# A change to a kernel

A Trainium2 kernel in raw Bass. Each change is traced through the code before it is run; then its result is given, and at the end why.

## The inputs

From the reference program:

~~~python
kernel_name = 'mk_conv_preact_d2_conv_nchw128_r2_985831'
~~~

The reference program's inputs, by name, type and shape:

~~~text
x: float32 [16, 64, 64, 64]
L0_conv_w_in: float32 [128, 64]
L0_conv_b_in: float32 [128]
L0_conv_kg_w1: float32 [128, 128]
L0_conv_kg_b1: float32 [128]
L0_conv_kg_w2: float32 [1152, 128]
L0_conv_kg_b2: float32 [1152]
L0_conv_w_out: float32 [64, 128]
L0_conv_b_out: float32 [64]
L1_conv_w_off: float32 [18, 64, 3, 3]
L1_conv_b_off: float32 [18]
L1_conv_w_mask: float32 [9, 64, 3, 3]
L1_conv_b_mask: float32 [9]
L1_conv_w_def: float32 [64, 64, 3, 3]
L1_conv_w_1x1: float32 [64, 91, 1, 1]
L1_conv_b_1x1: float32 [64]
L1_conv_bn_gamma: float32 [64]
L1_conv_bn_beta: float32 [64]
L1_conv_bn_mean: float32 [64]
L1_conv_bn_var: float32 [64]
~~~

## The kernel

This version passes the check below. Parts that the changes do not touch are left out, as marked.

~~~python
from contextlib import ExitStack
import concourse.bass as bass
from concourse import mybir
F32 = mybir.dt.float32
I32 = mybir.dt.int32
ALU = mybir.AluOpType
ACT = mybir.ActivationFunctionType
B, C, H, W = 16, 64, 64, 64
HID = 2 * C
PIX = H * W
KK = 9
CH = 512
NCH = PIX // CH
ROWS = CH // W
TILES = CH // 128
NT = PIX // 128
PW = W + 2
TR = H + 1
REC = 2 * C
OM = 41
MROW = 32
# ... lines 22 to 39 left out
    for units, step in plan:
# ... lines 41 to 49 left out
MEAN, VAR, POOL, UNITS, KERN = 400, 401, 402, 403, 404
MATH_STEPS = 17
REC_SLOT = 32 * NCH // 2
def build(nc, ins, out):
# ... lines 54 to 57 left out
    with ExitStack() as ctx:
# ... lines 59 to 62 left out
        def sem(name):
            return ctx.enter_context(nc.semaphore(name))
        ident = sb("ident", [128, 128])
        pair2 = sb("pair2", [128, 128])
        grid = sb("grid", [128, NT, 2 * KK])
        base = sb("base", [128, B])
        w_in = sb("w_in", [128, HID])
        w_out = sb("w_out", [HID, 2 * C])
        kg_w1 = sb("kg_w1", [HID, HID])
        kg_w2 = sb("kg_w2", [HID, KK, HID])
# ... lines 73 to 76 left out
        b_1x1 = sb("b_1x1", [C, 1])
        kg_b2 = sb("kg_b2", [HID, KK])
        w_tap = sb("w_tap", [128, KK, C])
        eps_c = sb("eps_c", [128, 1])
        half_c = sb("half_c", [128, 1])
        one_c = sb("one_c", [128, 1])
        half_bom = sb("half_bom", [OM, 1])
        bn_scale = sb("bn_scale", [C, 1])
        bn_shift = sb("bn_shift", [C, 1])
        bn_tmp = sb("bn_tmp", [C, 1])
        stat0 = sb("stat0", [128, NCH, 6])
        aggr0 = sb("aggr0", [128, 2])
        dev0 = sb("dev0", [128, 1])
        sq0 = sb("sq0", [128, 1])
        std0 = sb("std0", [128, 1])
        pooled = sb("pooled", [128, 1])
        hcx = sb("hcx", [128, 1])
# ... lines 94 to 97 left out
        mr0 = sb("mr0", [128, 2])
        kb = sb("kb", [128, KK])
        diag = sb("diag", [128, PE_TAPS, 128])
        yc = sb("yc", [128, 2, CH])
        uc = sb("uc", [128, 2, CH])
# ... lines 103 to 115 left out
        px = sb("px", [128, NT, OM])
        pt = sb("pt", [128, NT, 2 * KK])
        fl = sb("fl", [128, NT, 2 * KK])
        w0 = sb("w0", [128, NT, 2 * KK])
        ti = sb("ti", [128, NT, 2 * KK], I32)
        cat = sb("cat", [128, 2, PIX])
        idx = sb("idx", [128, 2 * NCH, KK, TILES], I32)
        wgt = sb("wgt", [128, 2 * NCH, KK, TILES, 4])
        w_def = wgt[:, :, :, :, :].rearrange("p g k t d -> p (g k t d)")[0:C, 0:KK * HID].rearrange("p (k o) -> p k o", k=KK)
        ixu = sb("ixu", [128, KK, TILES], I32)
# ... lines 126 to 131 stand in the diff
        yo_ps = ps("yo_ps")
        tr_ps = ps("tr_ps")
        om_ps = ps("om_ps")
        ms_ps = ps("ms_ps")
        weights_in = sem("weights_in")
        cleared = sem("cleared")
        border_out = sem("border_out")
        set_chain = sem("set_chain")
        set_dve, set_pe, set_act = sem("set_dve"), sem("set_pe"), sem("set_act")
        tick_pe, tick_act, tick_dve, tick_pool = sem("tick_pe"), sem("tick_act"), sem("tick_dve"), sem("tick_pool")
        x_in = [sem("x_in_lower"), sem("x_in_upper")]
        x_stat_done, kernel_dve, kernel_pe, kernel_act = sem("x_stat_done"), sem("kernel_dve"), sem("kernel_pe"), sem("kernel_act")
        n0_done, xh_mm, xh_done = sem("n0_done"), sem("xh_mm"), sem("xh_done")
        conv, taps_mm = sem("conv"), sem("taps_mm")
        clip, mished = sem("clip"), sem("mished")
        exp_done, ln_done, tanh_done = sem("exp_done"), sem("ln_done"), sem("tanh_done")
        yo_mm, x1_done, st_done = sem("yo_mm"), sem("x1_done"), sem("st_done")
        gn_dve, gn_pe, gn_act = sem("gn_dve"), sem("gn_pe"), sem("gn_act")
        np_done = sem("np_done")
        stg_done, tr_mm, rec_done = sem("stg_done"), sem("tr_mm"), sem("rec_done")
        rec_out = [sem("rec_out0"), sem("rec_out1")]
# ... lines 153 to 159 stand in the diff
        zs_done, th_done, mul_done, oc_done, oc_out = (sem("zs_done"), sem("th_done"), sem("mul_done"),
                                                       sem("oc_done"), sem("oc_out"))
        tick = {"pe": tick_pe, "act": tick_act, "dve": tick_dve, "pool": tick_pool}
        def held(eng, who, s, v):
            eng.wait_ge(s, v)
            eng.sem_inc(tick[who], 1)
        WEIGHTS = {
# ... lines 167 to 171 left out
        }
        ALL_WEIGHTS = 16 * len(WEIGHTS)
        b_in, kg_b1, b_out = vec[:, 0:1], vec[:, 1:2], vec[:, 2:3]
        b_om, gamma, beta = vec[0:OM, 3:4], vec[0:C, 4:5], vec[0:C, 5:6]
        bn_mean, bn_var = vec[0:C, 6:7], vec[0:C, 7:8]
        def span(c):
            return bass.ds(c * CH, CH)
        def inner(buf, lo, hi, r0, c0):
            return buf[lo:hi, bass.ds(r0, ROWS), c0:c0 + W]
        block = ctx.enter_context(nc.Block())
        @block.sync
        def _(sp):
            sp.sem_inc(rec_out[0], 32)
            sp.sem_inc(rec_out[1], 32)
            sp.sem_inc(last_out, 16)
            sp.sem_inc(oc_out, 16)
            def load_x(n, h):
                if not isinstance(n, int) or n > 0:
                    sp.wait_ge(x_in[h], n * 16)
                sp.dma_start(xb[C * h:C * h + C, n % 2, :], x[n, :, :] if isinstance(n, int) else x[bass.ds(n, 1), :, :].rearrange("o c p -> (o c) p")).then_inc(x_in[h], 16)
            def store_last(n):
                sp.wait_ge(last_rec, n + 1)
                sp.dma_start(table[bass.ds((n % 2) * TR + H, 1), 1:1 + W, :].rearrange("o x d -> (o x) d"), rec_l[:, :]).then_inc(last_out, 16)
# ... lines 195 to 249 left out
        def _(pool):
# ... lines 251 to 254 left out
            def image(b):
# ... lines 256 to 258 left out
                with pool.Fori(0, NCH) as g:
                    for k in range(KK):
                        held(pool, "pool", ixu_done, (b * NCH + g) * KK + (k + 1))
                        for t in range(TILES):
                            pool.indirect_dma_start(gat[:, k, t * 2 * REC:(t + 1) * 2 * REC], None, table_rows,
                                                    bass.IndirectOffsetOnAxis(ixu[:, k, t:t + 1], 0)).then_inc(gathered[k], 16)
# ... lines 265 to 267 left out
        def _(pe):
            pe.sem_inc(xh_mm, 2)
            pe.sem_inc(yo_mm, 2)
            pe.sem_inc(tr_mm, 2)
            pe.sem_inc(px_mm, 2)
            pe.sem_inc(z_mm, 3)
            pe.wait_ge(weights_in, ALL_WEIGHTS)
            for k in range(KK):
                m = pe.matmul(tap_ps[k // 8][:, (k % 8) * C:(k % 8 + 1) * C], w_def[:, k, :], w_1x1a[:, :], start=True, stop=True)
            m.then_inc(set_pe, 1)
            pe.wait_ge(set_dve, 1)
            def x_mean(n):
                pe.wait_ge(kernel_dve, n * KERNEL_STEPS + 1)
                pe.matmul(ms_ps[:, MEAN:MEAN + 1], pair2[C:, :], aggr0[C:, 0:1], start=True, stop=True).then_inc(kernel_pe, 1)
            def x_var(n):
                pe.wait_ge(kernel_dve, n * KERNEL_STEPS + 4)
                pe.matmul(ms_ps[:, VAR:VAR + 1], pair2[C:, :], sq0[C:, :], start=True, stop=True).then_inc(kernel_pe, 1)
            def x_norm(n):
                pe.wait_ge(kernel_dve, n * KERNEL_STEPS + 6)
                pe.matmul(ms_ps[:, POOL:POOL + 1], w_in[C:, :], dev0[C:, :], start=True, stop=True).then_inc(kernel_pe, 1)
            def hidden_units(n):
                pe.wait_ge(kernel_act, n * 3 + 2)
                pe.matmul(ms_ps[:, UNITS:UNITS + 1], kg_w1[:, :], pooled[:, :], start=True, stop=True).then_inc(kernel_pe, 1)
            def kernels(n):
                pe.wait_ge(kernel_act, n * 3 + 3)
                for k in range(KK):
                    m = pe.matmul(ms_ps[:, KERN + k:KERN + k + 1], kg_w2[:, k, :], hcx[:, :], start=True, stop=True)
                m.then_inc(kernel_pe, 1)
            def hidden(n, s):
                held(pe, "pe", x1_done, n * NCH + 1)
                held(pe, "pe", rec_done, n * NCH + 1)
                held(pe, "pe", om_act, n * NCH + 2)
                for j in range(2):
                    q = n * NCH + s * 2 + j
                    pe.wait_ge(n0_done, q + 2)
                    held(pe, "pe", xh_done, q + 1)
                    pe.matmul((xh_ps, yo_ps)[j][:, :], w_in[C:, :], n0[C:, j, :], start=True, stop=True).then_inc(xh_mm, 1)
            def taps(n, s, j):
                held(pe, "pe", xh_done, n * NCH + (NCH + 2))
                held(pe, "pe", kernel_dve, n * KERNEL_STEPS + KERNEL_STEPS)
                held(pe, "pe", conv, (n * NCH + s * 2) * CONV_STEPS + 1)
                for k in range(PE_TAPS):
# ... lines 310 to 321 stand in the diff
            def group_var(n):
                pe.wait_ge(gn_dve, n * GN_STEPS + 4)
                pe.matmul(ms_ps[:, 1:2], pair2[:, :], sq1[:, :], start=True, stop=True).then_inc(gn_pe, 1)
            def last_row(n):
                held(pe, "pe", last_stg, n + 1)
                pe.transpose(ms_ps[0:W, 128:128 + REC], stg_l[:, :], ident[:, :]).then_inc(last_mm, 1)
                held(pe, "pe", last_rec, n + 1)
            def to_table(n, s):
                q0 = n * NCH + s * 2
                for j in range(2):
                    pe.wait_ge(stg_done, q0 + (j + 1))
                    pe.wait_ge(rec_done, q0 + 1)
                    for t in range(TILES):
                        m = pe.transpose((tr_ps, xh_ps)[j][:, t * 128:(t + 1) * 128], stg[:, j, t * 128:(t + 1) * 128], ident[:, :])
                    m.then_inc(tr_mm, 1)
            def offsets(n, c, j):
                held(pe, "pe", om_act, n * NCH + c + 1)
                for i in range(6):
                    m = pe.matmul((om_ps, yo_ps)[j][0:OM, :], w_om[:, i, :], inner(np1, 0, 128, c * ROWS + 2 * (i // 3), i % 3),
                                  start=(i == 0), stop=(i == 5))
                m.then_inc(om_mm, 1)
# ... lines 343 to 369 left out
            x_mean(0)
            x_var(0)
            x_norm(0)
            hidden_units(0)
# ... lines 374 to 391 stand in the diff
                         "last_row": lambda b, g, i: last_row(b + 1), "to_table": lambda b, g, i: to_table(b + 1, i),
                         "offsets": lambda b, g, i: offsets(b + 1, i, i % 2), "to_pixels": lambda b, g, i: to_pixels(b + 1, i)} if more else {}
                if further:
                    steps["hidden"] = lambda b, g, i: hidden(b + 2, i)
# ... lines 396 to 399 left out
                    steps["kernels"] = lambda b, g, i: kernels(b + 2)
                group(b, 0, PLAN_FIRST, sample, steps)
                with pe.Fori(1, 4) as g:
                    group(b, g, PLAN_BLOCK0, sample, steps)
# ... lines 404 to 414 stand in the diff
                image(b, True, True)
            image(B - 2, True, False)
            image(B - 1, False, False)
        @block.scalar
        def _(act):
            act.sem_inc(xh_done, 2)
            act.sem_inc(px_done, 1)
            act.sem_inc(tap_done, 2)
            act.sem_inc(zs_done, 1)
            act.sem_inc(rec_done, 1)
            act.sem_inc(om_act, 2)
            act.wait_ge(weights_in, ALL_WEIGHTS)
            act.wait_ge(cleared, 6)
            act.activation(bn_tmp[:, :], bn_var, ACT.Sqrt, bias=eps_c[0:C, :]).then_inc(set_act, 1)
            def x_var(n):
                act.wait_ge(kernel_pe, n * 5 + 2)
                act.activation(std0[:, :], ms_ps[:, VAR:VAR + 1], ACT.Sqrt, bias=eps_c[:, :]).then_inc(kernel_act, 1)
            def x_norm(n):
                act.wait_ge(kernel_pe, n * 5 + 3)
                act.activation(pooled[:, :], ms_ps[:, POOL:POOL + 1], ACT.Identity, bias=b_in).then_inc(kernel_act, 1)
            def hidden_units(n):
                act.wait_ge(kernel_pe, n * 5 + 4)
                act.activation(hcx[:, :], ms_ps[:, UNITS:UNITS + 1], ACT.Relu, bias=kg_b1).then_inc(kernel_act, 1)
            def hidden(n, s):
                held(act, "act", conv, n * (NCH * CONV_STEPS) + 1)
                for j in range(2):
# ... lines 441 to 458 stand in the diff
            def last_row(n):
                act.wait_ge(np_done, n * 2 + 2)
                act.activation(stg_l[:, :], np1[:, H, 1:1 + W], ACT.Copy).then_inc(last_stg, 1)
                act.wait_ge(last_mm, n + 1)
                act.wait_ge(last_out, n * 16 + 16)
                act.activation(rec_l[:, :], ms_ps[0:W, 128:128 + REC], ACT.Copy).then_inc(last_rec, 1)
            def stage(n, s):
                for j in range(2):
                    held(act, "act", tr_mm, n * NCH + s * 2 + (j + 1))
                    act.activation(stg[:, j, :].rearrange("p (r w) -> p r w", r=ROWS), inner(np1, 0, 128, (s * 2 + j) * ROWS, 1), ACT.Copy).then_inc(stg_done, 1)
            def to_table(n, s):
                for j in range(2):
                    act.wait_ge(tr_mm, n * NCH + s * 2 + (j + 3))
                    act.wait_ge(rec_out[j], (n * (NCH // 2) + s) * 32 + 32)
                    act.activation(rec[:, j, :, :].rearrange("p t d -> p (t d)"), (tr_ps, xh_ps)[j][:, :], ACT.Copy).then_inc(rec_done, 1)
            def offsets(n, c, j):
                q = n * NCH + c
                bank = (om_ps, yo_ps)[j]
                act.wait_ge(om_mm, q + 1)
                act.wait_ge(px_mm, q + 1)
                act.activation(omc[0:MROW, j, :], bank[0:MROW, :], ACT.Identity, bias=b_om[0:MROW, :])
                act.activation(omc[MROW:OM, j, :], bank[MROW:OM, :], ACT.Tanh, bias=half_bom[MROW:OM, :], scale=0.5).then_inc(om_act, 1)
                act.wait_ge(om_act, q + 3)
                act.activation(omc[MROW:OM, j, :], omc[MROW:OM, j, :], ACT.Identity, bias=half_c[MROW:OM, :], scale=0.5).then_inc(om_done, 1)
            def to_pixels(n, s):
                q0 = n * NCH + s * 2
                held(act, "act", om_done, q0 + 2)
                act.activation(cat[0:OM, n % 2, bass.ds(s * (2 * CH), 2 * CH)], omc[:, :, :].rearrange("p j c -> p (j c)"), ACT.Copy).then_inc(cat_done, 2)
                held(act, "act", px_mm, q0 + 4)
                act.activation(px[:, bass.ds(s * (2 * TILES), 2 * TILES), :],
                               ms_ps[:, 0:2 * TILES * OM].rearrange("p (t o) -> p t o", o=OM), ACT.Copy).then_inc(px_done, 2)
            def sample(b, g, lo=0, hi=KK, indices=1):
# ... lines 491 to 494 left out
                for k in range(lo, hi):
# ... lines 496 to 498 left out
                    if indices:
                        act.activation(ixu[:, k, :], idx[:, bass.ds((q + 1) % (2 * NCH), 1), k, :].rearrange("p o t -> p (o t)"), ACT.Copy).then_inc(ixu_done, 1)
# ... lines 501 to 504 left out
                act.activation(zs[:, :], z_ps[0:C, :], ACT.Identity, bias=bn_shift[:, :], scale=bn_scale[:, :]).then_inc(zs_done, 1)
                act.wait_ge(zs_done, q + 2)
                act.activation(th[:, :], zs[:, :], ACT.Tanh, scale=0.5).then_inc(th_done, 1)
# ... lines 508 to 510 left out
                sample(b, g, lo, hi, 0)
            x_var(0)
            x_norm(0)
# ... lines 514 to 535 stand in the diff
                         "stage": lambda b, g, i: stage(b + 1, i), "to_table": lambda b, g, i: to_table(b + 1, i),
                         "offsets": lambda b, g, i: offsets(b + 1, i, i % 2), "to_pixels": lambda b, g, i: to_pixels(b + 1, i)} if more else {}
                if further:
                    steps["hidden"] = lambda b, g, i: hidden(b + 2, i)
                    steps["x_var"] = lambda b, g, i: x_var(b + 2)
                    steps["x_norm"] = lambda b, g, i: x_norm(b + 2)
                    steps["hidden_units"] = lambda b, g, i: hidden_units(b + 2)
                group(b, 0, PLAN_FIRST, sample, steps)
                with act.Fori(1, 4) as g:
                    group(b, g, PLAN_BLOCK0, sample, steps)
# ... lines 546 to 554 stand in the diff
                image(b, True, True)
            image(B - 2, True, False)
            image(B - 1, False, False)
        @block.vector
        def _(dve):
            dve.sem_inc(x1_done, 1)
            dve.sem_inc(oc_done, 1)
            dve.sem_inc(conv, 1)
            dve.sem_inc(n0_done, 1)
# ... lines 564 to 588 stand in the diff
                    held(dve, "dve", xh_mm, q + 1)
                    dve.tensor_scalar(n0[C:, j, :], xb[C:, n % 2, span(s * 2 + j)], mr0[C:, 0:1], mr0[C:, 1:2],
                                      ALU.subtract, ALU.mult).then_inc(n0_done, 1)
            def x_stats(n, s):
                held(dve, "dve", x_in[1], n * 16 + 16)
                for j in range(2):
                    dve.bn_stats(stat0[C:, bass.ds(s * 2 + j, 1), :].rearrange("p o s -> p (o s)"), xb[C:, n % 2, span(s * 2 + j)]).then_inc(x_stat_done, 1)
            def x_mean(n):
                held(dve, "dve", x_stat_done, n * NCH + NCH)
                dve.bn_aggr(aggr0[C:, :], stat0[C:, :, :].rearrange("p c s -> p (c s)")).then_inc(kernel_dve, 1)
            def x_var(n):
                done = n * KERNEL_STEPS
                dve.wait_ge(kernel_pe, n * 5 + 1)
                dve.tensor_copy(mr0[C:, 0:1], ms_ps[C:, MEAN:MEAN + 1]).then_inc(kernel_dve, 1)
                dve.tensor_tensor(dev0[C:, :], aggr0[C:, 0:1], ms_ps[C:, MEAN:MEAN + 1], ALU.subtract).then_inc(kernel_dve, 1)
                dve.wait_ge(kernel_dve, done + 3)
                dve.scalar_tensor_tensor(sq0[C:, :], dev0[C:, :], dev0[C:, :], aggr0[C:, 1:2], ALU.mult, ALU.add).then_inc(kernel_dve, 1)
            def x_norm(n):
                done = n * KERNEL_STEPS
                dve.wait_ge(kernel_act, n * 3 + 1)
                dve.reciprocal(mr0[C:, 1:2], std0[C:, :]).then_inc(kernel_dve, 1)
                held(dve, "dve", kernel_dve, done + 5)
                dve.tensor_tensor(dev0[C:, :], dev0[C:, :], mr0[C:, 1:2], ALU.mult).then_inc(kernel_dve, 1)
            def kernels(n):
                done = n * KERNEL_STEPS
                dve.wait_ge(kernel_pe, n * 5 + 5)
                dve.tensor_tensor(kb[:, :], ms_ps[:, KERN:KERN + KK], kg_b2[:, :], ALU.add).then_inc(kernel_dve, 1)
# ... lines 616 to 628 stand in the diff
                            so_far = (tr_ps, om_ps)[j][:, :].rearrange("p (r w) -> p r w", r=ROWS)
                        else:
                            dve.wait_ge(conv, q0 * CONV_STEPS + (2 * (k - PE_TAPS) + j))
                            so_far = acc
                        dve.scalar_tensor_tensor(acc, src, kb[:, k:k + 1], so_far, ALU.mult, ALU.add).then_inc(conv, 1)
# ... lines 634 to 646 stand in the diff
                    q = n * NCH + s * 2 + j
                    own = xb[:, n % 2, span(s * 2 + j)]
                    held(dve, "dve", yo_mm, q + 3)
                    dve.scalar_tensor_tensor(own, (xh_ps, yo_ps)[j][:, :], b_out, own, ALU.add, ALU.add).then_inc(x1_done, 1)
                    held(dve, "dve", x1_done, q + 2)
                    dve.bn_stats(stat1[:, bass.ds(s * 2 + j, 1), :].rearrange("p o s -> p (o s)"), own).then_inc(st_done, 1)
# ... lines 653 to 655 left out
            def group_var(n):
                dve.wait_ge(gn_pe, n * 2 + 1)
                dve.tensor_copy(gmean1[:, :], ms_ps[:, 0:1]).then_inc(gn_dve, 1)
                dve.tensor_tensor(dev1[:, :], aggr1[:, 0:1], ms_ps[:, 0:1], ALU.subtract).then_inc(gn_dve, 1)
                dve.wait_ge(gn_dve, n * GN_STEPS + 3)
                dve.scalar_tensor_tensor(sq1[:, :], dev1[:, :], dev1[:, :], aggr1[:, 1:2], ALU.mult, ALU.add).then_inc(gn_dve, 1)
            def normalise(n, half):
                if half == 0:
                    dve.wait_ge(gn_act, n + 1)
                    dve.reciprocal(rstd1[:, :], std1[:, :]).then_inc(gn_dve, 1)
                    held(dve, "dve", gn_dve, n * GN_STEPS + 5)
                lo, r0 = half * C, 1 - half
# ... lines 668 to 703 stand in the diff
                    held(dve, "dve", math, b * MATH_STEPS + MATH_STEPS)
                for k in range(lo, hi):
                    patch = gat[:, k, :].rearrange("p (n c) -> p n c", c=C)
                    wk = wgt[:, bass.ds(q % (2 * NCH), 1), k, :, :].rearrange("p o t d -> p (o t d)")
                    dve.wait_ge(gathered[k], q * (16 * TILES) + 16 * TILES)
                    dve.tensor_tensor(patch, patch, wk.unsqueeze(2).to_broadcast([128, TILES * 4, C]), ALU.mult).then_inc(scaled, 1)
            def finish(b, g):
                q = b * NCH + g
                dve.wait_ge(th_done, q + 1)
                dve.scalar_tensor_tensor(th[:, :], th[:, :], 1.0, zs[:, :], ALU.add, ALU.mult).then_inc(mul_done, 1)
                dve.wait_ge(mul_done, q + 1)
                held(dve, "dve", oc_out, q * 16 + 16)
                dve.scalar_tensor_tensor(oc[:, :], th[:, :], 0.5, xb[0:C, b % 2, span(g)], ALU.mult, ALU.add).then_inc(oc_done, 1)
# ... lines 717 to 732 stand in the diff
            for half in range(2):
# ... lines 734 to 741 stand in the diff
                         "residual": lambda b, g, i: residual(b + 1, g), "group_mean": lambda b, g, i: group_mean(b + 1),
                         "group_var": lambda b, g, i: group_var(b + 1), "normalise": lambda b, g, i: normalise(b + 1, i),
                         "points": lambda b, g, i: points(b + 1, i)} if more else {}
# ... lines 745 to 753 left out
                with dve.Fori(1, 4) as g:
                    group(b, g, PLAN_BLOCK0, sample, steps)
                group(b, 4, PLAN_NORM, sample, steps)
# ... lines 757 to 767 stand in the diff
            image(B - 2, True, False)
            image(B - 1, False, False)
def kernel(**inputs):
# ... lines 771 to 781 left out
    grid = np.zeros((128, NT, 2 * KK), np.float32)
# ... lines 783 to 786 left out
    arrays["w_in"] = np.ascontiguousarray(np.tile(get("L0_conv_w_in").T, (2, 1)))
    arrays["w_out"] = np.tile(get("L0_conv_w_out").T, (1, 2))
# ... lines 789 to 824 left out
~~~

## The check

Each version is built for the chip and then run in the instruction-level simulator with its race detector on. The run must end, and the outputs must be finite and agree with the reference within bounds. A version can fail by a data race, a semaphore race, a deadlock, NaN or inf, wrong values, a read of memory that it has not written, or a refusal by the build. The simulator fills memory that was never written with NaN and refuses most reads of bytes that still belong to an earlier tile.

## Change 1, to the kernel above

~~~diff
--- before.py
+++ after.py
@@ -126,6 +126,7 @@
         gat = sb("gat", [128, KK, TILES * 2 * REC])
         val = sb("val", [128, 3, CH])
         oc = sb("oc", [C, CH])
+        work = [(yc, uc), tuple(gat[:, i, :].rearrange("p (j c) -> p j c", j=2) for i in range(2))]
         tap_ps = [ps("tap_ps0"), ps("tap_ps1")]
         z_ps = ps("z_ps")
         xh_ps = ps("xh_ps")
@@ -153,7 +154,7 @@
         last_stg, last_mm, last_rec, last_out = sem("last_stg"), sem("last_mm"), sem("last_rec"), sem("last_out")
         om_mm, om_act, om_done, cat_done = sem("om_mm"), sem("om_act"), sem("om_done"), sem("cat_done")
         px_mm, px_done = sem("px_mm"), sem("px_done")
-        math = sem("math")
+        math, first_math = sem("math"), sem("first_math")
         ixu_done = sem("ixu_done")
         gathered = [sem(f"gathered{k}") for k in range(KK)]
         scaled, tap_mm, tap_done, z_mm = sem("scaled"), sem("tap_mm"), sem("tap_done"), sem("z_mm")
@@ -310,12 +311,12 @@
                     m = pe.matmul((tr_ps, om_ps)[j][:, :], diag[:, k, :], inner(xh, 0, 128, (s * 2 + j) * ROWS + k // 3, k % 3),
                                   start=(k == 0), stop=(k == PE_TAPS - 1))
                 m.then_inc(taps_mm, 1)
-            def project(n, s):
+            def project(n, s, buf=0):
                 for j in range(2):
                     q = n * NCH + s * 2 + j
                     pe.wait_ge(mished, q + 1)
                     pe.wait_ge(x1_done, n * NCH + s * 2 + 1)
-                    pe.matmul((xh_ps, yo_ps)[j][:, :], w_out[:, :], uc[:, j, :], start=True, stop=True).then_inc(yo_mm, 1)
+                    pe.matmul((xh_ps, yo_ps)[j][:, :], w_out[:, :], work[buf][1][:, j, :], start=True, stop=True).then_inc(yo_mm, 1)
             def group_mean(n):
                 pe.wait_ge(gn_dve, n * GN_STEPS + 1)
                 pe.matmul(ms_ps[:, 0:1], pair2[:, :], aggr1[:, 0:1], start=True, stop=True).then_inc(gn_pe, 1)
@@ -374,18 +375,32 @@
             kernels(0)
             for s in range(NCH // 2):
                 hidden(0, s)
-            with pe.Fori(0, NCH // 2) as s:
-                for j in range(2):
-                    taps(0, s, j)
-                project(0, s)
+            for s in range(NCH // 2 + 1):
+                for j in range(2):
+                    if s < NCH // 2:
+                        taps(0, s, j)
+                if s > 0:
+                    project(0, s - 1, (s - 1) % 2)
             group_mean(0)
             group_var(0)
             last_row(0)
-            with pe.Fori(0, NCH // 2) as s:
-                to_table(0, s)
-                offsets(0, s * 2, 0)
-                offsets(0, s * 2 + 1, 1)
+            to_table(0, 0)
+            for s in range(NCH // 2):
+                for j in range(2):
+                    offsets(0, s * 2 + j, j)
+                if s == 0:
+                    to_table(0, 1)
                 to_pixels(0, s)
+                if s == 0:
+                    to_table(0, 2)
+                    to_table(0, 3)
+                    x_mean(1)
+                if s == 1:
+                    x_var(1)
+                if s == 2:
+                    x_norm(1)
+                    hidden_units(1)
+                    kernels(1)
             def image(b, more, further):
                 steps = {"taps": lambda b, g, i: taps(b + 1, g, i), "project": lambda b, g, i: project(b + 1, g),
                          "group_mean": lambda b, g, i: group_mean(b + 1), "group_var": lambda b, g, i: group_var(b + 1),
@@ -404,11 +419,6 @@
                 group(b, 4, PLAN_NORM, sample, steps)
                 for i in range(3):
                     group(b, 5 + i, PLAN_PREPARE[i], sample, steps)
-            x_mean(1)
-            x_var(1)
-            x_norm(1)
-            hidden_units(1)
-            kernels(1)
             for s in range(NCH // 2):
                 hidden(1, s)
             with pe.Fori(0, B - 2) as b:
@@ -441,18 +451,21 @@
                     held(act, "act", xh_mm, n * NCH + s * 2 + (j + 3))
                     act.activation(inner(xh, 0, 128, (s * 2 + j) * ROWS + 1, 1), (xh_ps, yo_ps)[j][:, :].rearrange("p (r w) -> p r w", r=ROWS),
                                    ACT.Identity, bias=b_in).then_inc(xh_done, 1)
-            def exp(n, s):
+            def exp(n, s, buf=0):
+                u = work[buf][1]
                 for j in range(2):
                     act.wait_ge(clip, n * NCH + s * 2 + (j + 1))
-                    act.activation(uc[:, j, :], uc[:, j, :], ACT.Exp).then_inc(exp_done, 1)
-            def ln(n, s):
+                    act.activation(u[:, j, :], u[:, j, :], ACT.Exp).then_inc(exp_done, 1)
+            def ln(n, s, buf=0):
+                u = work[buf][1]
                 for j in range(2):
                     act.wait_ge(exp_done, n * NCH + s * 2 + (j + 1))
-                    act.activation(uc[:, j, :], uc[:, j, :], ACT.Ln, bias=one_c[:, :]).then_inc(ln_done, 1)
-            def tanh(n, s):
+                    act.activation(u[:, j, :], u[:, j, :], ACT.Ln, bias=one_c[:, :]).then_inc(ln_done, 1)
+            def tanh(n, s, buf=0):
+                u = work[buf][1]
                 for j in range(2):
                     act.wait_ge(ln_done, n * NCH + s * 2 + (j + 1))
-                    act.activation(uc[:, j, :], uc[:, j, :], ACT.Tanh).then_inc(tanh_done, 1)
+                    act.activation(u[:, j, :], u[:, j, :], ACT.Tanh).then_inc(tanh_done, 1)
             def group_var(n):
                 act.wait_ge(gn_pe, n * 2 + 2)
                 act.activation(std1[:, :], ms_ps[:, 1:2], ACT.Sqrt, bias=eps_c[:, :]).then_inc(gn_act, 1)
@@ -514,22 +527,35 @@
             hidden_units(0)
             for s in range(NCH // 2):
                 hidden(0, s)
-            with act.Fori(0, NCH // 2) as s:
-                exp(0, s)
-                ln(0, s)
-                tanh(0, s)
+            for s in range(NCH // 2):
+                exp(0, s, s % 2)
+                ln(0, s, s % 2)
+                tanh(0, s, s % 2)
             act.wait_ge(set_dve, 2)
             group_var(0)
             last_row(0)
-            with act.Fori(0, NCH // 2) as s:
-                stage(0, s)
-                to_table(0, s)
-                offsets(0, s * 2, 0)
-                offsets(0, s * 2 + 1, 1)
+            stage(0, 0)
+            to_table(0, 0)
+            for s in range(NCH // 2):
+                if s == 0:
+                    stage(0, 1)
+                for j in range(2):
+                    offsets(0, s * 2 + j, j)
+                if s == 0:
+                    to_table(0, 1)
                 to_pixels(0, s)
-            act.wait_ge(math, MATH_STEPS)
-            for k in range(KK):
-                act.activation(ixu[:, k, :], idx[:, 0, k, :], ACT.Copy).then_inc(ixu_done, 1)
+                if s == 0:
+                    for i in (2, 3):
+                        stage(0, i)
+                        to_table(0, i)
+                    act.wait_ge(first_math, MATH_STEPS)
+                    for k in range(KK):
+                        act.activation(ixu[:, k, :], idx[:, 0, k, :], ACT.Copy).then_inc(ixu_done, 1)
+                if s == 1:
+                    x_var(1)
+                if s == 2:
+                    x_norm(1)
+                    hidden_units(1)
             def image(b, more, further):
                 steps = {"exp": lambda b, g, i: exp(b + 1, g), "ln": lambda b, g, i: ln(b + 1, g), "tanh": lambda b, g, i: tanh(b + 1, g),
                          "group_var": lambda b, g, i: group_var(b + 1), "last_row": lambda b, g, i: last_row(b + 1),
@@ -546,9 +572,6 @@
                 group(b, 4, PLAN_NORM, sample, steps)
                 for i in range(3):
                     group(b, 5 + i, PLAN_PREPARE[i], (sample, sample, sample_last if more else sample_end)[i], steps)
-            x_var(1)
-            x_norm(1)
-            hidden_units(1)
             for s in range(NCH // 2):
                 hidden(1, s)
             with act.Fori(0, B - 2) as b:
@@ -564,25 +587,6 @@
             dve.memset(eps_c[:, :], EPS).then_inc(cleared, 1)
             dve.memset(half_c[:, :], 0.5).then_inc(cleared, 1)
             dve.memset(one_c[:, :], 1.0).then_inc(cleared, 1)
-            step = [0]
-            chain = set_chain
-            def then(inst):
-                step[0] += 1
-                inst.then_inc(chain, 1)
-                dve.wait_ge(chain, step[0])
-            dve.wait_ge(weights_in, ALL_WEIGHTS)
-            dve.wait_ge(set_pe, 1)
-            then(dve.tensor_copy(w_tap[:, 0:8, :].rearrange("p k c -> p (k c)"), tap_ps[0][:, :]))
-            then(dve.tensor_copy(w_tap[:, 8, :], tap_ps[1][:, 0:C]))
-            dve.sem_inc(set_dve, 1)
-            dve.wait_ge(set_act, 1)
-            then(dve.reciprocal(bn_scale[:, :], bn_tmp[:, :]))
-            then(dve.tensor_tensor(bn_scale[:, :], bn_scale[:, :], gamma, ALU.mult))
-            then(dve.tensor_tensor(bn_shift[:, :], b_1x1[:, :], bn_mean, ALU.subtract))
-            then(dve.tensor_tensor(bn_shift[:, :], bn_shift[:, :], bn_scale[:, :], ALU.mult))
-            then(dve.tensor_tensor(bn_shift[:, :], bn_shift[:, :], beta, ALU.add))
-            then(dve.tensor_scalar(half_bom[:, :], b_om, 0.5, None, ALU.mult))
-            dve.sem_inc(set_dve, 1)
             def hidden(n, s):
                 for j in range(2):
                     q = n * NCH + s * 2 + j
@@ -616,13 +620,13 @@
                 held(dve, "dve", kernel_dve, done + 7)
                 for k in range(PE_TAPS):
                     dve.tensor_scalar(diag[:, k, :], ident[:, :], kb[:, k:k + 1], None, ALU.mult).then_inc(kernel_dve, 1)
-            def convolve(n, s, row):
+            def convolve(n, s, row, buf=0):
                 if row == 1:
                     held(dve, "dve", xh_done, n * NCH + (NCH + 2))
                 q0 = n * NCH + s * 2
                 for k in range(3 * row, 3 * row + 3):
                     for j in range(2):
-                        acc = yc[:, j, :].rearrange("p (r w) -> p r w", r=ROWS)
+                        acc = work[buf][0][:, j, :].rearrange("p (r w) -> p r w", r=ROWS)
                         src = inner(xh, 0, 128, (s * 2 + j) * ROWS + k // 3, k % 3)
                         if k == PE_TAPS:
                             dve.wait_ge(taps_mm, q0 + (j + 1))
@@ -634,13 +638,16 @@
                 if row < 2:
                     return
                 for j in range(2):
-                    dve.wait_ge(yo_mm, q0 + (j + 1))
+                    if not isinstance(n, int) or n > 0:
+                        dve.wait_ge(yo_mm, q0 + (j + 1))
+                    elif s > 1:
+                        dve.wait_ge(yo_mm, q0 + (j - 1))
                     dve.wait_ge(conv, q0 * CONV_STEPS + (2 * CONV_STEPS + j))
-                    dve.tensor_scalar(uc[:, j, :], yc[:, j, :], 20.0, None, ALU.min).then_inc(clip, 1)
-            def project(n, s):
+                    dve.tensor_scalar(work[buf][1][:, j, :], work[buf][0][:, j, :], 20.0, None, ALU.min).then_inc(clip, 1)
+            def project(n, s, buf=0):
                 for j in range(2):
                     dve.wait_ge(tanh_done, n * NCH + s * 2 + (j + 1))
-                    dve.tensor_tensor(uc[:, j, :], uc[:, j, :], yc[:, j, :], ALU.mult).then_inc(mished, 1)
+                    dve.tensor_tensor(work[buf][1][:, j, :], work[buf][1][:, j, :], work[buf][0][:, j, :], ALU.mult).then_inc(mished, 1)
             def residual(n, s):
                 held(dve, "dve", x_in[0], n * 16 + 16)
                 for j in range(2):
@@ -668,36 +675,42 @@
                 dve.tensor_scalar(np1[lo:lo + C, r0:r0 + H, 1:1 + W],
                                   xb[lo:lo + C, n % 2, :].rearrange("p (r w) -> p r w", r=H),
                                   gmean1[lo:lo + C, :], rstd1[lo:lo + C, :], ALU.subtract, ALU.mult).then_inc(np_done, 1)
-            def points(n, part):
+            def points_of(n, part, counter, before, g0, groups):
                 def then(i, inst):
-                    inst.then_inc(math, 1)
-                    held(dve, "dve", math, n * MATH_STEPS + i)
-                slots = bass.ds((n % 2) * NCH, NCH)
+                    inst.then_inc(counter, 1)
+                    held(dve, "dve", counter, before + i)
+                slots = bass.ds((n % 2) * NCH + g0, groups)
+                tiles = bass.ds(g0 * TILES, groups * TILES)
                 if part == 0:
-                    held(dve, "dve", px_done, n * NCH + (NCH + 1))
-                    then(1, dve.tensor_tensor(pt[:, :, :], px[:, :, 0:2 * KK], grid[:, :, :], ALU.add))
-                    then(2, dve.tensor_scalar(pt[:, :, :], pt[:, :, :], -1.0, float(H), ALU.max, ALU.min))
-                    then(3, dve.tensor_copy(ti[:, :, :], pt[:, :, :]))
-                    then(4, dve.tensor_copy(fl[:, :, :], ti[:, :, :]))
-                    then(5, dve.tensor_tensor(w0[:, :, :], fl[:, :, :], pt[:, :, :], ALU.is_gt))
-                    then(6, dve.tensor_tensor(fl[:, :, :], fl[:, :, :], w0[:, :, :], ALU.subtract))
+                    held(dve, "dve", px_done, n * NCH + (g0 + groups + 1))
+                    then(1, dve.tensor_tensor(pt[:, tiles, :], px[:, tiles, 0:2 * KK], grid[:, tiles, :], ALU.add))
+                    then(2, dve.tensor_scalar(pt[:, tiles, :], pt[:, tiles, :], -1.0, float(H), ALU.max, ALU.min))
+                    then(3, dve.tensor_copy(ti[:, tiles, :], pt[:, tiles, :]))
+                    then(4, dve.tensor_copy(fl[:, tiles, :], ti[:, tiles, :]))
+                    then(5, dve.tensor_tensor(w0[:, tiles, :], fl[:, tiles, :], pt[:, tiles, :], ALU.is_gt))
+                    then(6, dve.tensor_tensor(fl[:, tiles, :], fl[:, tiles, :], w0[:, tiles, :], ALU.subtract))
                 if part == 1:
-                    then(7, dve.tensor_scalar(fl[:, :, :], fl[:, :, :], float(H - 1), None, ALU.min))
-                    then(8, dve.tensor_tensor(pt[:, :, :], pt[:, :, :], fl[:, :, :], ALU.subtract))
-                    then(9, dve.tensor_scalar(w0[:, :, :], pt[:, :, :], -1.0, 1.0, ALU.mult, ALU.add))
-                    then(10, dve.scalar_tensor_tensor(fl[:, :, 0:KK], fl[:, :, 0:KK], float(PW), fl[:, :, KK:2 * KK], ALU.mult, ALU.add))
+                    then(7, dve.tensor_scalar(fl[:, tiles, :], fl[:, tiles, :], float(H - 1), None, ALU.min))
+                    then(8, dve.tensor_tensor(pt[:, tiles, :], pt[:, tiles, :], fl[:, tiles, :], ALU.subtract))
+                    then(9, dve.tensor_scalar(w0[:, tiles, :], pt[:, tiles, :], -1.0, 1.0, ALU.mult, ALU.add))
+                    then(10, dve.scalar_tensor_tensor(fl[:, tiles, 0:KK], fl[:, tiles, 0:KK], float(PW), fl[:, tiles, KK:2 * KK], ALU.mult, ALU.add))
                     then(11, dve.tensor_scalar(idx[:, slots, :, :].rearrange("p g k t -> p g t k"),
-                                               fl[:, :, 0:KK].rearrange("p (g t) k -> p g t k", g=NCH),
+                                               fl[:, tiles, 0:KK].rearrange("p (g t) k -> p g t k", g=groups),
                                                base[:, bass.ds(n, 1)], None, ALU.add))
                 if part == 2:
-                    then(12, dve.tensor_tensor(w0[:, :, 0:KK], w0[:, :, 0:KK], px[:, :, MROW:OM], ALU.mult))
-                    then(13, dve.tensor_tensor(pt[:, :, 0:KK], pt[:, :, 0:KK], px[:, :, MROW:OM], ALU.mult))
+                    then(12, dve.tensor_tensor(w0[:, tiles, 0:KK], w0[:, tiles, 0:KK], px[:, tiles, MROW:OM], ALU.mult))
+                    then(13, dve.tensor_tensor(pt[:, tiles, 0:KK], pt[:, tiles, 0:KK], px[:, tiles, MROW:OM], ALU.mult))
                     wx, wy = (w0, pt), (w0, pt)
                     for d in range(4):
                         then(14 + d, dve.tensor_tensor(
                             wgt[:, slots, :, :, d].rearrange("p g k t -> p g t k"),
-                            wx[d // 2][:, :, KK:2 * KK].rearrange("p (g t) k -> p g t k", g=NCH),
-                            wy[d % 2][:, :, 0:KK].rearrange("p (g t) k -> p g t k", g=NCH), ALU.mult))
+                            wx[d // 2][:, tiles, KK:2 * KK].rearrange("p (g t) k -> p g t k", g=groups),
+                            wy[d % 2][:, tiles, 0:KK].rearrange("p (g t) k -> p g t k", g=groups), ALU.mult))
+            def points(n, part):
+                points_of(n, part, math, n * MATH_STEPS, 0, NCH)
+            def first_points(s):
+                for part in range(3):
+                    points_of(0, part, first_math, s * MATH_STEPS, 2 * s, 2)
             def sample(b, g, lo=0, hi=KK):
                 q = b * NCH + g
                 if lo == 0:
@@ -717,16 +730,37 @@
             for s in range(NCH // 2):
                 x_stats(0, s)
             x_mean(0)
+            step = [0]
+            chain = set_chain
+            def then(inst):
+                step[0] += 1
+                inst.then_inc(chain, 1)
+                dve.wait_ge(chain, step[0])
+            dve.wait_ge(weights_in, ALL_WEIGHTS)
+            dve.wait_ge(set_pe, 1)
+            then(dve.tensor_copy(w_tap[:, 0:8, :].rearrange("p k c -> p (k c)"), tap_ps[0][:, :]))
+            then(dve.tensor_copy(w_tap[:, 8, :], tap_ps[1][:, 0:C]))
+            dve.sem_inc(set_dve, 1)
+            dve.wait_ge(set_act, 1)
+            then(dve.reciprocal(bn_scale[:, :], bn_tmp[:, :]))
+            then(dve.tensor_tensor(bn_scale[:, :], bn_scale[:, :], gamma, ALU.mult))
+            then(dve.tensor_tensor(bn_shift[:, :], b_1x1[:, :], bn_mean, ALU.subtract))
+            then(dve.tensor_tensor(bn_shift[:, :], bn_shift[:, :], bn_scale[:, :], ALU.mult))
+            then(dve.tensor_tensor(bn_shift[:, :], bn_shift[:, :], beta, ALU.add))
+            then(dve.tensor_scalar(half_bom[:, :], b_om, 0.5, None, ALU.mult))
+            dve.sem_inc(set_dve, 1)
             x_var(0)
             x_norm(0)
             kernels(0)
             for s in range(NCH // 2):
                 hidden(0, s)
-            with dve.Fori(0, NCH // 2) as s:
-                for row in (1, 2):
-                    convolve(0, s, row)
-                project(0, s)
-                residual(0, s)
+            for s in range(NCH // 2 + 1):
+                if s < NCH // 2:
+                    for row in (1, 2):
+                        convolve(0, s, row, s % 2)
+                if s > 0:
+                    project(0, s - 1, (s - 1) % 2)
+                    residual(0, s - 1)
             dve.wait_ge(border_out, 48)
             group_mean(0)
             group_var(0)
@@ -734,8 +768,16 @@
                 normalise(0, half)
             for s in range(NCH // 2):
                 x_stats(1, s)
-            for part in range(3):
-                points(0, part)
+            x_mean(1)
+            first_points(0)
+            x_var(1)
+            first_points(1)
+            x_norm(1)
+            first_points(2)
+            kernels(1)
+            hidden(1, 0)
+            first_points(3)
+            dve.sem_inc(math, MATH_STEPS)
             def image(b, more, further):
                 steps = {"convolve": lambda b, g, i: convolve(b + 1, g, i),
                          "project": lambda b, g, i: project(b + 1, g),
@@ -757,11 +799,7 @@
                 for i in range(3):
                     group(b, 5 + i, PLAN_PREPARE[i], sample, steps)
                 finish(b, NCH - 1)
-            x_mean(1)
-            x_var(1)
-            x_norm(1)
-            kernels(1)
-            for s in range(NCH // 2):
+            for s in range(1, NCH // 2):
                 hidden(1, s)
             with dve.Fori(0, B - 2) as b:
                 image(b, True, True)
~~~

### Trace

1. The diff, hunk by hunk.
   - `work` pairs `(yc, uc)` with views of `gat[:, 0]` and `gat[:, 1]`.
   - `first_math` is a new semaphore.
   - PE `project`, ACT `exp`/`ln`/`tanh` and DVE `convolve`/`project` take `buf`. The clip wait on `yo_mm` changes for image 0.
   - PE, ACT and DVE prologues are unrolled. Projection lags convolution by one trip.
   - `to_table`, `offsets` and `to_pixels` of image 0 are reordered. The image 1 chain `x_mean`..`kernels` (bank `ms_ps`, columns 400 to 412) moves between them.
   - DVE setup (`set_chain`) moves after `x_mean(0)`.
   - `points` becomes `points_of`. Image 0 runs four parts of two groups, then `dve.sem_inc(math, MATH_STEPS)`.
   - `hidden(1, 0)` on DVE moves earlier.

2. Shapes. `gat[:, i, :]` holds TILES*2*REC = 4*2*128 = 1024 elements, which is j=2 by 512. The views match `yc` and `uc`, and no SBUF is added. The operands are fp32 SBUF starting at partition 0, used by PE, ACT and DVE, all of which can read SBUF.

3. Does the double buffer overwrite a live value? The clip for s=2 writes `uc`, last read by the matmuls of s=0. `yo_mm` starts at 2, so matmul q0-4+j brings it to q0-4+j+1+2 = q0+j-1, exactly the value in `dve.wait_ge(yo_mm, q0 + (j - 1))`. For s=2 this is 3 and 4; for s=3 it is 5 and 6. Trips 0 and 1 are first uses. The accumulator for s=2 is written after `residual(0, 0)` has waited for `yo_mm` at q+3, which follows the `mished` reads. For image 1, s=0, the old wait is 9 and 10, later than every image 0 use of `uc`. No overwrite.

4. Can the lag deadlock? PE trip 1: `taps` waits `conv >= 2*CONV_STEPS+1`, met by `convolve(0)`, which DVE issues in trip 0. Then `project(0, 0)` waits for `mished`, which DVE produces after `convolve(0, 1)`, and that needs only the taps just issued. `project(0, 1)` waits `x1_done >= 3`, given by `residual(0, 0)`. The last trip has no taps and drains s=3. No cycle.

5. Do gathers meet the borrowed `gat`? Pool waits `ixu_done`. ACT makes `ixu` after `first_math >= 17`, which DVE reaches after `residual(0, 3)` has waited for the last `yo_mm`. That chain covers the PE read of `gat[:, 1]` and the DVE read of `gat[:, 0]`. Closed by `act.wait_ge(first_math, MATH_STEPS)`.

6. The moved setup: `x_stats(0)` and `x_mean(0)` need only `x_in[1]`. `w_def` lies over `wgt` slots 0 to 7 (8*144 = 1152 = KK*HID), and DVE still waits `set_pe` before writing `wgt`. ACT waits `set_dve` at 2 before `half_bom`; PE waits it at 1. Sound.

7. `points_of`: part s waits `px_done >= 2s+3`. `px_done` starts at 1 and gains 2 per `to_pixels`, so part s needs s+1 of them. Tiles 8s to 8s+7 match the px write. Counters run 0, 17, 34, 51. Every step is waited for before `sem_inc(math, 17)`, so image 1 starts at 18 as before. ACT reads of `idx` for later groups depend on waits in omitted lines 491 to 498.

8. `to_table` order: PE `to_table(0, 1)` needs `stg_done` 3 and 4 and `rec_done` 3. ACT issues `stage(0, 1)` and `to_table(0, 0)` first. Parts 2 and 3 agree likewise. DVE `hidden(1, 0)` waits `xh_mm` 9 and 10; it is 10 after image 0. No hang.

9. Bank `ms_ps` is now shared in time. `to_pixels` fills columns 0 to 327 by PE, and ACT reads them. `x_mean(1)` writes column 400 on PE after `to_table(0, 2)` and `to_table(0, 3)`, which wait `stg_done` 5 to 8. ACT gives these after its px copy of s=0, and ACT is a FIFO. That first sharing is ordered.

10. At s=1, PE runs `to_pixels(0, 1)` and then `x_var(1)`. The printed wait of `x_var(1)` is `kernel_dve >= KERNEL_STEPS + 4`. DVE reaches it soon after `first_points(0)`, without waiting for px of s=1. ACT meanwhile waits `px_mm` and reads `ms_ps[:, 0:2 * TILES * OM]`. Does anything hold the PE write to column 401 until that read ends? No printed line does. A trailing `px_done` wait could stand in omitted lines 343 to 369.

11. A second pair does not depend on such a wait. `kernels(1)` on DVE reads `ms_ps[:, KERN:KERN + KK]` after `first_points(2)`, seventeen chained steps. ACT, after `hidden_units(1)`, goes straight to the offsets and cat copy of s=3. PE, after `kernels(1)`, goes on to `offsets` and to the `to_pixels(0, 3)` transposes into the same bank. The printed waits there are `om_act`, which comes from ACT. None comes from DVE's read of KERN. The old code ran the whole chain after the last `to_pixels`, and the next `ms_ps` use lay behind `taps`, which waits for all `KERNEL_STEPS`.

12. Do separate columns close this? Columns 0 to 327 and 404 to 412 differ in bytes. The Trainium skill's PSUM page says that two engines in the same bank and quadrant at once collide even at disjoint columns, and that a semaphore must guard the bank. Byte separation protects values only.

13. Weighing: the buffers, counters and queue orders traced above close. Bank `ms_ps` stays open, at least in PE `x_var(1)` against ACT's px copy and in PE `to_pixels(0, 3)` against DVE `kernels(1)`. Omitted PE lines could order the first. The forecast is a PSUM bank conflict, with real doubt, because the bytes do not overlap.

Verdict before the run: it fails with a data race (chance of passing: 46 in 100).

### Result

The version failed with a data race.

~~~text
PsumBankConflict: PSUM bank conflict (core 0): PE WRITE(ms_ps) and the earlier DVE READ(ms_ps) both use PSUM bank 7, partitions 64-95, and nothing orders them: the earlier instruction is DVE instruction #152 and engine PE is only synchronized with DVE instructions through #150.
Prior Instruction I-6666 : DVE TensorTensor out=[dt.float32@dev0_set+64:[[1, 64], [1, 1]]] in=[dt.float32@aggr0_set+128:[[2, 64], [1, 1]], dt.float32@ms_ps_set+33168:[[512, 64], [1, 1]]] op=AluOpType.subtract  update:S[kernel_dve]++1
Current Instruction I-937 :  PE Matmult out=[dt.float32@ms_ps_set:[[512, 128], [1, 41]]] in=[dt.float32@ident_set:[[128, 41], [1, 41]], dt.float32@omc_set:[[1024, 41], [1, 128]]] start_tensor_calc=True stop_tensor_calc=True is_transpose=True tile_size=(64, 128) tile_position=(0, 0) 
~~~

## Trying a fix

DVE I-6666 subtracts `ms_ps` at offset 33168 = 64*512 + 400, so it reads `MEAN` in DVE `x_var`. PE I-937 transposes `omc` into columns 0 to 40, a left-out `to_pixels` line. The change puts PE `x_mean(1)` before `to_pixels(0, 1)`; the image 1 mean is then read while PE goes on to these transposes. PE waits for `kernel_dve` only later, in `x_var(1)`. Step 11 found this slip for `kernels(1)`, not for this pair. A repair that keeps the chain in bank `ms_ps` must finish each DVE read before the next transposes: `KERNEL_STEPS + 4` covers subtract (3) and `sq0` (4), `KERNEL_STEPS + 7` covers `kb`. Likewise `x_var(1)` and `x_norm(1)` must follow ACT's pixel copies: `px_done` 1 + 2*(s + 1), which is 5 and 7. PE, the writer, is where to wait.

~~~diff
--- before.py
+++ after.py
@@ -391,4 +391,8 @@
                 if s == 0:
                     to_table(0, 1)
+                if s == 1:
+                    held(pe, "pe", kernel_dve, KERNEL_STEPS + 4)
+                if s == 3:
+                    held(pe, "pe", kernel_dve, KERNEL_STEPS + 7)
                 to_pixels(0, s)
                 if s == 0:
@@ -397,6 +401,8 @@
                     x_mean(1)
                 if s == 1:
+                    held(pe, "pe", px_done, 5)
                     x_var(1)
                 if s == 2:
+                    held(pe, "pe", px_done, 7)
                     x_norm(1)
                     hidden_units(1)
~~~

The waits hand bank `ms_ps` from one user to the next. No cycle shows: DVE `x_var(1)` needs `px_done` 3 and `x_mean(1)`, `kernels(1)` needs `px_done` 7 and PE's own chain, and ACT's copies need only transposes already issued. ACT's `VAR`, `POOL` and `UNITS` reads precede the later `om_done`, for which `to_pixels` likely waits. The remaining doubt is the left-out `sample` waits and a later fault that this one hid, so passing is likely but not sure. Chance of passing: 76 in 100.

The patched version passed the check.

The pass bears out the cure: the first `kernel_dve` hold orders the reported `MEAN` reads before the transposes of `to_pixels(0, 1)`. The second `kernel_dve` hold and the two `px_done` holds were not tested alone. Whether they are needed rests on left-out lines, and so does the wait of `to_pixels` for `om_done`. It was not run on a chip. "ACT's copies need only transposes already issued" is false: ACT also waits for `first_math` and, before the s=2 copy, `x_var(1)`; no cycle follows. `KERNEL_STEPS + 3` would cover the mean reads. Overlap of these reads with the transposes is given up.

## Why change 1 failed

The deciding rule is the message's, and the Trainium skill's PSUM page agrees: PE writing while DVE reads one bank and quadrant collides even at disjoint columns. Before the change, `x_mean(1)` stood after the last `to_pixels` in program order on PE, and on DVE after `points(0, part)`, whose `px_done` wait covered all pixel copies. A chip would be harmed if the two overlap in time (not run).

The trace in hindsight. The forecast was right. Steps 10 to 12 decided it: `ms_ps` shared between the image 1 chain and the `to_pixels` transposes, which must be guarded by bank and quadrant, not by column.

The pair reported is another one. Step 13 lists what "stays open" as `x_var(1)` against ACT's copy and `to_pixels(0, 3)` against `kernels(1)`; it leaves out DVE's MEAN reads against `to_pixels(0, 1)`, although step 10 named `to_pixels(0, 1)` and saw that PE runs it before the wait of `x_var(1)`.

The last sentence of step 12 is false, and with it the reason that step 13 gives for its doubt. By the PSUM page, a colliding read mostly returns wrong data, and a collision does not need the same bytes, so separate columns do not protect the values.

Recounted and right: 9 and 10 for `xh_mm`, 2s+3 for `px_done`, 1152 for `w_def`.

Step 10 rested on left-out PE lines, and step 11 on those and the plans. The first result settles neither named pair. The patched version orders both with printed waits, and its pass does not show whether left-out lines already ordered either.

To carry over. When a chain of small PSUM results is moved between other uses of the same bank, list every access of every engine to that bank, the earliest included, and find the wait that orders each against every access of another engine in the same quadrants; separate columns do not help, while separate quadrants or banks do.
